# Multi-head attention followed by two mixture-of-experts layers over sixteen samples

A Trainium2 kernel in raw Bass, and a series of changes to it. Each change is traced through the code, then its result is given.

The kernel runs sixteen samples through an attention pipeline in steps `i`, with sample `i - 1` entering at step `i` and later stages working on earlier samples. The tensor engine forms scores for four groups of four heads in two alternating PSUM banks. The vector engine takes the maxima, the scalar engine writes the exponentials into `ps[0]` and `ps[1]`, and the tensor engine transposes them for the product with the values. Pool expands the queries and routes tokens with indirect DMAs, the SP queue loads and stores, and the two expert layers follow. Every order between engines is made by counted semaphores, such as `a_in_ps`, `top_ready`, `exp_done` and `pT_in_ps`, which advance by four per sample.

## The inputs

The reference program's inputs, by name, type and shape:

~~~text
x: float32 [16, 128, 128]
fside_BxSxS_0: float32 [16, 128, 128]
itok_B_18_1004: int32 [16]
itok_B_0_2: int32 [16]
L0_cond_Wq: float32 [128, 128]
L0_cond_bq: float32 [128]
L0_cond_Wk: float32 [128, 128]
L0_cond_bk: float32 [128]
L0_cond_Wv: float32 [128, 128]
L0_cond_bv: float32 [128]
L0_cond_Wo: float32 [128, 128]
L0_cond_bo: float32 [128]
L0_cond_b_prev: float32 [1, 1, 128]
L0_cond_b_self: float32 [1, 1, 128]
L0_ffn_gate_w: float32 [128, 24]
L0_ffn_gate_b: float32 [24]
L0_ffn_w1: float32 [24, 128, 512]
L0_ffn_b1: float32 [24, 512]
L0_ffn_w2: float32 [24, 512, 128]
L0_ffn_b2: float32 [24, 128]
L1_cond_W1: float32 [128, 32]
L1_cond_b1: float32 [32]
L1_cond_v: float32 [32]
L1_ffn_gate_w: float32 [8, 128]
L1_ffn_w_gate: float32 [8, 128, 176]
L1_ffn_w_up: float32 [8, 128, 176]
L1_ffn_w_down: float32 [8, 176, 128]
L1_ffn_sw_gate: float32 [128, 352]
L1_ffn_sw_up: float32 [128, 352]
L1_ffn_sw_down: float32 [352, 128]
~~~

## The kernel

This version passes the check below. Parts that the changes do not touch are left out, as marked.

~~~python
from contextlib import ExitStack
import concourse.bass as bass
from concourse import mybir
ALU = mybir.AluOpType
ACT = mybir.ActivationFunctionType
AX_X = mybir.AxisListType.X
F32 = mybir.dt.float32
BF16 = mybir.dt.bfloat16
I32 = mybir.dt.int32
U32 = mybir.dt.uint32
P = 128
B = 16
H = 16
DH = P // H
NG, NJ = 4, 4
SCALE = float(DH) ** -0.5
BIG = 1.0e30
E0, F0 = 24, 512
C0 = F0 // P
RUNS = B + 1
REGION = RUNS * P
RING = 4
PAD_TILES = RING - 1
ZERO_TILES = 12
MIN_TILES = B * P * 2 // P
MAX_TILES = B * P * 2 // P + E0 + PAD_TILES + 1
YROWS = MAX_TILES * P
E1, F1 = 8, 176
FS = 2 * F1
FR = F1 - P
NSH = [(0, 128), (128, 128), (256, 96)]
NS1 = len(NSH)
RW = P + 2
TILES1 = B * P * 2 // P + E1
RING1 = 10
FILL_TILES = 14
FILLS = 10
XS_TILES = FILLS * FILL_TILES
YS1 = B * P * 2
A1 = 32
ROUTE_SCALE = 2.5
BLK = 4
NB = B // BLK
W = BLK * P
def attention_moe_kernel(nc, a, out, at_dram, ids_dram, ys_dram, xs1_dram, ys1_dram):
    ctx = ExitStack()
    with ctx:
        def sb(name, shape, dt=F32):
            return ctx.enter_context(nc.sbuf_tensor(name, shape, dt))
        def bank(name):
            return ctx.enter_context(nc.psum_tensor(name, [P, 512], F32))
        def sem(name):
            return ctx.enter_context(nc.semaphore(name))
# ... lines 54 to 91 left out
        woT, boR = rest_w[:, 0:P], rest_w[:, P:2 * P]
        gate0 = rest_w[:, 2 * P:2 * P + E0]
        biasB = rest_w[:, 2 * P + E0:3 * P + 2 * E0]
        bv_col, b1_col = (rest_w[:, 3 * P + 2 * E0 + n:3 * P + 2 * E0 + n + 1] for n in range(2))
        cbias = sb("cbias", [P, 3])
        second_w = sb("second_w", [P, A1 + E1 + 2 * FS + P])
        w1c = second_w[:, 0:A1]
        gate1T = second_w[:, A1:A1 + E1]
        wsg, wsu = (second_w[:, A1 + E1 + n * FS:A1 + E1 + (n + 1) * FS] for n in range(2))
        vB = second_w[0:A1, A1 + E1 + 2 * FS:]
        wgu1 = sb("wgu1", [P, E1, 2 * F1])
        wda1 = sb("wda1", [P, E1, P])
        wdb1 = sb("wdb1", [FR, E1, P])
        wsd = sb("wsd", [P, len(NSH), P])
        xfT = [sb(f"xfT{i}", [P, 2 * P]) for i in range(2)]
        kA = sb("kA", [P, P])
        qb, prod = (sb(n, [P, P]) for n in ("qb", "prod"))
        valid = poolbias
        cself, cdiff = sb("cself", [P, 1]), sb("cdiff", [P, 1])
        qexp = [sb(f"qexp{i}", [P, H, P]) for i in range(2)]
        v_third = sb("v_third", [P, NJ, P])
        v_room = [qexp[0][:, NJ:2 * NJ, :], qexp[1][:, NJ:2 * NJ, :], v_third[:, :, :]]
        v32 = [t.rearrange("p j (a c) -> p (j a) c", c=32) for t in v_room]
        v_flat = [t.rearrange("p j c -> p (j c)") for t in v_room]
        oT = qexp[0][:, 2 * NJ:2 * NJ + 2, :].rearrange("p g q -> p (g q)")
        kexp = [t[:, 3 * NJ:4 * NJ, :] for t in qexp]
        rowmask = sb("rowmask", [P, NG])
        mx = sb("mx", [P, H])
        ntop = sb("ntop", [P, H])
        sm = sb("sm", [P, H])
        nself = [sb(f"nself{i}", [P, H]) for i in range(2)]
# ... lines 123 to 229 left out
        pool_const = sem("pool_const")
        dve_const = sem("dve_const")
        cb_in_ps = sem("cb_in_ps")
        cb_ready = sem("cb_ready")
        wog_ready = sem("wog_ready")
        s_in = [sem(f"s_in{i}") for i in range(2)]
        t_in_ps = sem("t_in_ps")
        a_in_ps = sem("a_in_ps")
        qb_ready = sem("qb_ready")
        t1_ready = sem("t1_ready")
        mid_in_ps = sem("mid_in_ps")
        mid_read = sem("mid_read")
        z_in_ps = sem("z_in_ps")
        kqv_in_ps = sem("kqv_in_ps")
        kT_ready = sem("kT_ready")
        kA_ready = sem("kA_ready")
        kexp_zeroed = sem("kexp_zeroed")
        rows_masked = sem("rows_masked")
        prod_ready = sem("prod_ready")
        qexp_pool = sem("qexp_pool")
        v_ready = sem("v_ready")
        shift_ready = sem("shift_ready")
        ws_ready = sem("ws_ready")
        top_ready = sem("top_ready")
        oT_ready = sem("oT_ready")
        v_zeroed = sem("v_zeroed")
        kexp_ready = sem("kexp_ready")
        exp_done = sem("exp_done")
        pT_in_ps = sem("pT_in_ps")
        pT_ready = sem("pT_ready")
        pv_done = sem("pv_done")
        att_ready = sem("att_ready")
# ... lines 262 to 336 left out
        VW = DH + 1
        ps_ks, ps_k = psY[:, 0:P], psY[:, P:2 * P]
        ps_self = psY[:, 2 * P:2 * P + H]
        ps_rank, ps_tot = (psY[:, 2 * P + H + E0 * k:2 * P + H + E0 * (k + 1)] for k in range(2))
# ... lines 341 to 347 left out
        def place(g, t):
            return 2 * NG * (g // 2) + 2 * t + g % 2
        FIRST_CONSTS = 8
        CONSTS = 17
        ALL_CONSTS = CONSTS + 20
        CHAIN_TYPES = 13
        STEPS = B + 6
        FRONT_PE, FRONT_ACT, BACK_PE, BACK_ACT, BACK_DVE = 3, 3, 5, 4, 5
        LOADS = 6
        def active(i, lag):
            return 0 <= i - lag < B
        def atleast(eng, s, v):
            if v > 0:
                eng.wait_ge(s, v)
        def carry(eng):
            eng.sem_inc(carried, 1)
        block = ctx.enter_context(nc.Block())
        @block.sync
        def _(sp):
            def load(i):
                atleast(sp, mid_in_ps, i - 1)
                sp.dma_start(xfT[i % 2][:, :], a["xfT"][i]).then_inc(s_in[i % 2], 16)
# ... lines 370 to 386 left out
            def store(b):
                sp.wait_ge(a_ready, b + 1)
                sp.dma_start(at_dram[b], a_all[:, b, :]).then_inc(a_stored, 16)
            def keep_w2(e):
                for k in range(e, e + 2):
                    sp.dma_start(w2_all[:, k, :], a["L0_ffn_w2"][k]).then_inc(w2_in, 16)
            for i in range(4, LOADS):
                keep_w2(2 * (i - 4))
            sp.dma_start(b2_all, a["L0_ffn_b2"].unsqueeze(0).broadcast_to([P, E0, P])).then_inc(biases_in, 16)
            sp.wait_ge(pool_const, ALL_CONSTS)
            xs1_t = xs1_dram.rearrange("(g m p) d -> g p m d", p=P, m=FILL_TILES)
            for i in range(LOADS, B):
                load(i)
                store(i - LOADS)
                keep_w2(2 * (i - 4))
                sp.dma_start(xs1_t[i - LOADS], fill[:, :].unsqueeze(1).broadcast_to([P, FILL_TILES, RW])).then_inc(filled, 16)
            ys_t = ys_dram.rearrange("(j p) d -> p j d", p=P)
            for b in range(B - LOADS, B):
                for j in range((b - B + LOADS) * ZERO_TILES, MAX_TILES, 3 * ZERO_TILES) if b < B - LOADS + 3 else ():
                    sp.dma_start(ys_t[:, j:j + ZERO_TILES, :], zrow[:, :].unsqueeze(1).broadcast_to([P, ZERO_TILES, P])).then_inc(zeroed, 16)
                store(b)
            sp.wait_ge(plan_ready, 1)
            nl = sp.value_load(rounds[0:1, 0:1], min_val=MIN_TILES // RING - 1, max_val=MAX_TILES // RING - 1)
            w1_d = a["L0_ffn_w1"]
            def load_tile(j, r, wait):
                if wait is not None:
                    sp.wait_ge(gelu_done, C0 * wait)
                e = sp.value_load(table_i[0:1, bass.ds(j, 1)], min_val=0, max_val=E0 - 1)
                sp.dma_start(w1[r][:, :], w1_d[bass.ds(e, 1)].rearrange("o d f -> (o d) f")).then_inc(tile_in[r], 16)
            ys_t = ys_dram.rearrange("(j p) d -> j p d", p=P)
            BEHIND = RING
            def send(j, r):
                sp.wait_ge(y_ready, j + 1)
                sp.dma_start(ys_t[bass.ds(j, 1)].rearrange("o p d -> (o p) d"), yb[r][:, :]).then_inc(y_out[r], 16)
            def loads_and_sends(n):
                for r in ring:
                    load_tile(RING * n + r, r, RING * n + (r - RING + 1))
                    if not isinstance(n, int) or RING * n + r >= BEHIND:
                        send(RING * n + (r - BEHIND), (r - BEHIND) % RING)
# ... lines 426 to 458 left out
        def _(pool):
            g = nc.gpsimd
            def select(t, op, pattern, base, mult, fill):
                return g.affine_select(out=t, in_=t, compare_op=op, fill=fill, base=base, pattern=pattern,
                                       channel_multiplier=mult)
            steps = [0]
            def done(ins):
                steps[0] += 1
                ins.then_inc(pool_const, 1)
                pool.wait_ge(pool_const, steps[0])
            done(g.memset(ident[:, :], 0.0))
            done(select(ident[:, :], ALU.not_equal, [[-1, P]], 0, 1, 1.0))
# ... lines 471 to 495 left out
                if i == 1:
                    for k in range(2):
                        done(g.iota(rows[k][:, :, P:P + 1].bitcast(U32), pattern=[[2 * P, B], [0, 1]], base=k, channel_multiplier=2))
                    done(g.memset(fill[:, :], 0.0))
                    done(g.iota(fill[:, P:P + 1].bitcast(U32), pattern=[[0, 1]], base=YS1, channel_multiplier=1))
                    for t in range(8):
                        done(g.memset(pow8[0:1, t:t + 1], float(8 ** t)))
                    done(g.iota(region1[:, :], pattern=[[REGION, E1]], base=0, channel_multiplier=0, allow_small_or_imprecise_dtypes=True))
                    done(g.iota(held1[:, :], pattern=[[REGION, E1]], base=0, channel_multiplier=0, allow_small_or_imprecise_dtypes=True))
                    assert steps[0] == ALL_CONSTS
            def expand(b):
                if b == 0:
                    pool.wait_ge(rows_masked, 1)
                    pool.wait_ge(chain_c, 7)
                atleast(pool, a_in_ps, 4 * (b - 1))
                pool.wait_ge(qb_ready, b + 1)
                g.tensor_tensor(qexp[b % 2][:, 0:NJ, :], qb[:, :].unsqueeze(1).broadcast_to([P, NJ, P]),
                                headmask[:, :].unsqueeze(2).broadcast_to([P, NJ, P]), ALU.mult).then_inc(qexp_pool, 1)
            def send_tokens(b):
                pool.wait_ge(slots_ready, b + 1)
                g.tensor_copy(slots[:, b, :], slotf[:, b, :]).then_inc(slots_cast, 1)
                pool.wait_ge(slots_cast, b + 1)
                if b == 0:
                    pool.wait_ge(listed, 16 * (RUNS * E0 // (P // 2) + 1))
                for k in range(2):
                    g.indirect_dma_start(ids_dram.rearrange("r (t o) -> (r t) o", o=1), bass.IndirectOffsetOnAxis(ap=slots[:, b, k:k + 1], axis=0),
                                         tok[:, b:b + 1], None).then_inc(scattered, 16)
            for i in range(1, STEPS + 1):
                if active(i, 7):
                    send_tokens(i - 7)
                if active(i, 1):
                    expand(i - 1)
                second_layer_constants(i - 1)
            pool.wait_ge(plan_ready, 1)
            pool.wait_ge(scattered, 32 * B)
            g.indirect_dma_start(tile_ids[:, :], None, ids_dram,
                                 bass.IndirectOffsetOnAxis(ap=tile_list[:, 0:1], axis=0)).then_inc(rows_in, 16)
            def gather_tile(j, r, wait):
                if wait is not None:
                    pool.wait_ge(xT_in_ps, wait)
                g.tensor_copy(row_r[r][:, :], tile_rows[:, bass.ds(j, 1)]).then_inc(copied, 1)
                pool.wait_ge(copied, j + 1)
                carry(pool)
                g.indirect_dma_start(xt[r][:, :], None, at_dram.rearrange("b t d -> (b t) d"),
                                     bass.IndirectOffsetOnAxis(ap=row_r[r][:, 0:1], axis=0)).then_inc(xt_in[r], 16)
            pool.wait_ge(rows_ready, 1)
            pool.wait_ge(a_stored, 16 * B)
            for r in ring:
                gather_tile(r, r, None)
            nl = pool.value_load(rounds[0:1, 0:1], min_val=MIN_TILES // RING - 1, max_val=MAX_TILES // RING - 1)
            with pool.Fori(1, nl + 1) as n:
                for r in ring:
                    gather_tile(RING * n + r, r, RING * n + (r - RING + 1))
            gather_tile(RING * nl + RING, 0, RING * nl + 1)
            for r in ring:
                pool.wait_ge(y_out[r], 16)
            pool.wait_ge(yslot_ready, 1)
            for r in ring:
                pool.wait_ge(y_out[r], nl * 16 + 16)
            carry(pool)
            def collect(k):
                if k >= 2:
                    pool.wait_ge(x2_ready, k - 1)
                for t in range(BLK):
                    for s, y in ((0, y1), (1, y2)):
                        n = 2 * (BLK * k + t) + s
                        g.indirect_dma_start(y[k % 2][:, t, :], None, ys_dram,
                                             bass.IndirectOffsetOnAxis(ap=yslot[:, n:n + 1], axis=0)).then_inc(gathered[k % 2], 16)
            def send_rows(k):
                pool.wait_ge(b_act, BACK_ACT * k + 3)
                pool.wait_ge(b_dve, BACK_DVE * k + 5)
                for t in range(BLK):
                    b = BLK * k + t
                    for s in range(2):
                        g.indirect_dma_start(xs1_dram, bass.IndirectOffsetOnAxis(ap=places1[:, b, s:s + 1], axis=0),
                                             rows[s][:, b, :], None).then_inc(rows_sent, 16)
# ... lines 572 to 577 left out
            for j in range(TILES1):
                r = j % RING1
                pool.wait_ge(yb1_ready, j + 1)
                pool.wait_ge(xt1_in[r], 16 * (j // RING1 + 1))
                g.indirect_dma_start(ys1_dram, bass.IndirectOffsetOnAxis(ap=xt1[r][:, P:P + 1].bitcast(U32), axis=0),
                                     yb1[r][:, :], None, bounds_check=YS1 - 1, oob_is_err=False).then_inc(y1_sent[r], 16)
        @block.tensor
        def _(pe):
# ... lines 586 to 590 left out
            def scores(b, g):
                if not 0 <= b < B:
                    return
                if g == 0:
                    pe.wait_ge(qexp_pool, b + 1)
                    pe.wait_ge(kexp_ready, b + 1)
                atleast(pe, exp_done, 4 * b + (g - 1))
                pe.matmul(psA[g % 2][:, :], qexp[b % 2][:, g, :], kexp[b % 2].rearrange("p g k -> p (g k)"), start=True, stop=True).then_inc(a_in_ps, 1)
            def turned_weights(b, g):
                if not 0 <= b < B:
                    return
                pe.wait_ge(exp_done, 4 * b + (g + 1))
                atleast(pe, pT_ready, 4 * b + (g - 1))
                for j in range(NJ):
                    m = pe.transpose(psT[g % 2][:, j * P:(j + 1) * P], ps[g % 2][:, j, :], ident[:, :])
                m.then_inc(pT_in_ps, 1)
            def weighted_values(b, g):
# ... lines 608 to 610 left out
                if g == 0:
                    pe.wait_ge(v_ready, b + 1)
                    atleast(pe, oT_ready, b)
                a, o = g // 2, g % 2
                for t in range(NG):
                    at = 32 * place(g, t) - 16 * o
                    m = pe.matmul(psO[32 * t:32 * (t + 1), a * P:(a + 1) * P], v_flat[b % 3][:, at:at + 32],
# ... lines 618 to 703 left out
            def transpose_tile(j, r, n):
                pe.wait_ge(xt_in[r], 16 * (n + 1))
                pe.transpose(banks[4 + r % 2][:, 0:P], xt[r][:, :], ident[:, :]).then_inc(xT_in_ps, 1)
            def up(j, r, n, first):
                pe.wait_ge(tile_in[r], 16 * (n + 1))
                pe.wait_ge(xT_ready, j + 1)
                for c in range(C0):
                    if not first or r > 0:
                        pe.wait_ge(gelu_done, C0 * (j - 1) + (c + 1))
                    pe.matmul(banks[c][:, 0:P], w1[r][:, c * P:(c + 1) * P], xT[r % 2][:, :], start=True, stop=True).then_inc(hid_in_ps, 1)
            def down(j, r):
                e = pe.value_load(table_i[0:1, bass.ds(j, 1)], min_val=0, max_val=E0 - 1)
                for c in range(C0):
                    pe.wait_ge(gelu_done, C0 * j + (c + 1))
                    m = pe.matmul(banks[6 + r % 2][:, 0:P], hT[r % 2][:, c, :],
                                  w2_all[:, bass.ds(e, 1), c * P:(c + 1) * P].rearrange("p o d -> p (o d)"), start=(c == 0), stop=(c == C0 - 1))
                m.then_inc(t_in_ps, 1)
# ... lines 721 to 800 left out
            def shared_down(k):
                acc = pr[k % 2]
                pe.wait_ge(hsh_ready, NS1 * (k + 1))
                pe.wait_ge(b_act, BACK_ACT * k + 3)
                for t in range(BLK):
                    for c, (f, m) in enumerate(NSH):
                        y = pe.matmul(acc[:, t * P:(t + 1) * P], hsh[c][0:m, t * P:(t + 1) * P], wsd[0:m, c, :], start=(c == 0), stop=(c == NS1 - 1))
                y.then_inc(out_acc, 1)
# ... lines 809 to 821 left out
            def expert(j):
                if words[j // 8] is None:
                    words[j // 8] = pe.value_load(words1[0:1, j // 8:j // 8 + 1], min_val=0, max_val=8 ** 8 - 1)
                return (words[j // 8] // 8 ** (j % 8)) % 8
            def turn_tile1(j):
                r = j % RING1
                pe.wait_ge(xt1_in[r], 16 * (j // RING1 + 1))
                if j >= 2:
                    pe.wait_ge(xT1_ready, j - 1)
                pe.transpose(banks[j % 2][:, 0:P], xt1[r][:, 0:P], ident[:, :]).then_inc(xT1_in_ps, 1)
            def up1(j):
                e = expert(j)
                pe.wait_ge(xT1_ready, j + 1)
                if j >= 2:
                    pe.wait_ge(ht1_ready, j - 1)
                pe.matmul(banks[2 + j % 2][:, 0:2 * F1], xT1[j % 2][:, :], wgu1[:, bass.ds(e, 1), :].rearrange("p o f -> p (o f)"),
                          start=True, stop=True).then_inc(gu1_in_ps, 1)
            def turn_hidden1(j):
                pe.wait_ge(ht1_ready, j + 1)
                if j >= 2:
                    pe.wait_ge(hT1_ready, j - 1)
                for c in range(2):
                    m = pe.transpose(banks[4 + j % 2][:, c * P:(c + 1) * P], ht1[j % 2][:, c * P:(c + 1) * P], ident[:, :])
                m.then_inc(hT1_in_ps, 1)
# ... lines 846 to 866 left out
        def _(act):
            s = nc.scalar
            def weights(b, g):
                if not 0 <= b < B:
                    return
                act.wait_ge(top_ready, 4 * b + (g + 1))
                atleast(act, pT_in_ps, 4 * b + (g - 1))
                for t in range(NG):
                    h = place(g, t)
                    m = s.activation(ps[g % 2][:, t, :], psA[g % 2][:, t * P:(t + 1) * P], ACT.Exp, bias=ntop[:, h:h + 1])
                m.then_inc(exp_done, 1)
            def keep_turned(b, g):
                if not 0 <= b < B:
                    return
                act.wait_ge(pT_in_ps, 4 * b + (g + 1))
                atleast(act, pv_done, 4 * b + (g - 1))
                s.activation(pT[g % 2][:, :], psT[g % 2][:, :], ACT.Identity).then_inc(pT_ready, 1)
            for i in range(1, STEPS):
                weights(i - 3, 3)
                if active(i, 3):
                    act.wait_ge(shift_ready, i - 2)
                    atleast(act, att_ready, i - 4)
                    s.activation(ws[(i - 3) % 2][:, :], sm[:, :], ACT.Exp).then_inc(ws_ready, 1)
                keep_turned(i - 3, 2)
                weights(i - 2, 0)
                if active(i, 1):
                    if i == 1:
                        act.wait_ge(v_zeroed, 3)
                        act.wait_ge(chain_c, 4)
                    act.wait_ge(z_in_ps, i)
                    atleast(act, pv_done, 4 * (i - 3))
                    s.activation(v32[(i - 1) % 3][:, :, 0:VW], ps_v1, ACT.Identity, scale=keymask[:, i - 1:i]).then_inc(v_ready, 1)
                keep_turned(i - 3, 3)
                weights(i - 2, 1)
                if active(i, 1):
                    if i == 1:
                        act.wait_ge(cb_ready, 1)
                    act.wait_ge(q_in_ps, i)
                    atleast(act, qexp_pool, i - 1)
                    atleast(act, prod_ready, i - 1)
                    s.activation(qb[:, :], ps_q, ACT.Identity, bias=cbias[:, 2:3]).then_inc(qb_ready, 1)
                keep_turned(i - 2, 0)
                if active(i, 3):
                    act.wait_ge(pv_done, 4 * (i - 2))
                    atleast(act, mid_in_ps, i - 1)
                    s.activation(oT, psO[:, 0:2 * P], ACT.Identity).then_inc(oT_ready, 1)
                if active(i, 4):
                    if i == 4:
                        act.wait_ge(w_rest, 16 * 2)
                    act.wait_ge(att_in_ps, i - 3)
                    atleast(act, kqv_in_ps, i - 1)
                    s.activation(attT[i % 2][:, :], ps_att, ACT.Identity, bias=bv_col).then_inc(attT_ready, 1)
                weights(i - 2, 2)
                keep_turned(i - 2, 1)
            act.wait_ge(chain_l, 5 * B)
            s.activation(eg[:, :], gap[:, :], ACT.Exp).then_inc(gap_exp, 1)
            act.wait_ge(gap_exp, 1)
            s.activation(gelu_warm[:, :], eg[:, 0:1], ACT.Gelu)
            act.wait_ge(plan_ready, 1)
            nl = act.value_load(rounds[0:1, 0:1], min_val=MIN_TILES // RING - 1, max_val=MAX_TILES // RING - 1)
            def round_of_tiles(n, first):
                for r in ring:
                    j = RING * n + r
                    for c in range(C0):
                        act.wait_ge(hid_in_ps, C0 * j + (c + 1))
                        if c == 0:
                            if not first or r >= 2:
                                act.wait_ge(t_in_ps, RING * n + (r - 1))
                        s.activation(hT[r % 2][:, c, :], banks[c][:, 0:P], ACT.Gelu,
                                     bias=w1[r][:, F0 + c:F0 + c + 1]).then_inc(gelu_done, 1)
# ... lines 937 to 966 left out
            def shared(k, c):
                n, m = NS1 * k + c, NSH[c][1]
                act.wait_ge(gu_in_ps, n + 1)
                if n >= 2:
                    act.wait_ge(hsh_ready, n - 1)
                s.activation(sg[n % 2][0:m, :], (banks[2] if c != 1 else pc[k % 2])[0:m, :], ACT.Silu).then_inc(silu_done, 1)
# ... lines 973 to 993 left out
        def _(dve):
            v = nc.vector
            class Chain:
                def __init__(self, s, per):
                    self.s, self.per, self.k, self.base = s, per, 0, 0
                def start(self, b):
                    self.base, self.k = self.per * b, 0
                def add(self, ins):
                    self.k += 1
                    assert self.k <= self.per
                    ins.then_inc(self.s, 1)
                def link(self, ins):
                    self.add(ins)
                    dve.wait_ge(self.s, self.base + self.k)
                def join(self):
                    dve.wait_ge(self.s, self.base + self.k)
            cc = Chain(chain_c, 26)
            cc.start(0)
            v.memset(ps_v1[:, :, DH:VW], 1.0).then_inc(dve_const, 1)
            for t in v32:
                v.memset(t, 0.0).then_inc(v_zeroed, 1)
            for t in kexp:
                v.memset(t, 0.0).then_inc(kexp_zeroed, 1)
            dve.wait_ge(pool_const, FIRST_CONSTS)
            v.tensor_copy(ind_order[:, :].rearrange("p (a t g) -> p t a g", a=2, g=2), ind[:, :].rearrange("p (t a g) -> p t a g", a=2, g=2)).then_inc(dve_const, 1)
            dve.wait_ge(w_att, 16 * 2)
            dve.wait_ge(cb_in_ps, 1)
            v.tensor_tensor(cbias[:, 0:1], psY[:, 0:1], cols[:, 2:3], ALU.add)
            v.tensor_tensor(cbias[:, 1:2], psY[:, 1:2], cols[:, 2:3], ALU.add)
            v.tensor_tensor(cbias[:, 2:3], psY[:, 2:3], cols[:, 3:4], ALU.add).then_inc(cb_ready, 1)
            dve.wait_ge(cb_ready, 1)
            cc.add(v.tensor_tensor(cdiff[:, :], cbias[:, 1:2], cbias[:, 0:1], ALU.subtract))
            cc.link(v.tensor_copy(lens[:, :], lens_i))
            cc.add(v.tensor_scalar(haslen[:, :], lens[:, :], 1.0, -1.0, ALU.is_ge, ALU.mult))
            cc.add(v.tensor_scalar(keymask[:, :], lens[:, :], iota_p[:, 0:1], None, ALU.is_gt))
            cc.link(v.tensor_reduce(rowmask[:, :], ind[:, :].rearrange("p (g j) -> p g j", g=NG), AX_X, ALU.add))
            v.tensor_scalar(rowmask[:, :], rowmask[:, :], 0.0, None, ALU.is_gt).then_inc(rows_masked, 1)
            cc.add(v.tensor_tensor(valid[:, 0:2, :], iota_k[:, :].unsqueeze(1).broadcast_to([P, 2, P]),
                                   lens[:, 0:2].unsqueeze(2).broadcast_to([P, 2, P]), ALU.is_lt))
            cc.link(v.tensor_reduce(headmask[:, :], ind[:, :].rearrange("p (g j) -> p j g", g=NG), AX_X, ALU.add))
            def types_constants():
                cc.link(v.tensor_copy(types[:, :], types_i))
                cc.add(v.tensor_tensor(valid[:, 2:, :], iota_k[:, :].unsqueeze(1).broadcast_to([P, B - 2, P]),
                                       lens[:, 2:].unsqueeze(2).broadcast_to([P, B - 2, P]), ALU.is_lt))
                cc.add(v.tensor_scalar(is_pre[:, :], types[:, :], 0.0, None, ALU.is_equal))
                cc.link(v.tensor_scalar(is_post[:, :], types[:, :], 1.0, None, ALU.is_equal))
                cc.link(v.tensor_tensor(tmp_b[:, :], is_pre[:, :], is_post[:, :], ALU.add))
                cc.link(v.tensor_scalar(is_cloze[:, :], tmp_b[:, :], -1.0, 1.0, ALU.mult, ALU.add))
                assert cc.k == CHAIN_TYPES
                cc.add(v.tensor_scalar(tmp_c[:, 0:1], iota_p[:, 0:1], 1.0, None, ALU.add))
                cc.link(v.tensor_scalar(tmp_c[:, 1:2], iota_p[:, 0:1], -1.0, float(P), ALU.mult, ALU.add))
                cc.link(v.tensor_scalar(count[:, :], is_cloze[:, :], float(P - 1), None, ALU.mult))
                cc.link(v.scalar_tensor_tensor(out=count[:, :], in0=is_pre[:, :], scalar=tmp_c[:, 0:1], in1=count[:, :], op0=ALU.mult, op1=ALU.add))
                cc.link(v.scalar_tensor_tensor(out=count[:, :], in0=is_post[:, :], scalar=tmp_c[:, 1:2], in1=count[:, :], op0=ALU.mult, op1=ALU.add))
            cq, cn, cm, cl, cr = (Chain(x, y) for x, y in ((chain_q, 1), (chain_n, 3), (chain_m, 4), (chain_l, 5), (chain_r, 3)))
            hd = lambda t: t.rearrange("p (h d) -> p h d", h=H)
            def below_maximum(b, g):
                if not 0 <= b < B:
                    return
                ofg = lambda t: t[:, :].rearrange("p (a t o) -> p a o t", a=2, t=NG)[:, g // 2, g % 2, :]
                view = psA[g % 2][:, :].rearrange("p (t k) -> p t k", t=NG)
                if g == 0:
                    cm.start(b)
                dve.wait_ge(a_in_ps, 4 * b + (g + 1))
                atleast(dve, exp_done, 4 * b + (g - 1))
                cm.link(v.tensor_reduce(ofg(mx), view, AX_X, ALU.max, negate=True))
                v.tensor_tensor(ofg(ntop), ofg(mx), ofg(nself[b % 2]), ALU.min).then_inc(top_ready, 1)
            def attended(i):
# ... lines 1062 to 1074 left out
                if active(i, 3):
                    cn.join()
                    atleast(dve, att_in_ps, b - 1)
                    v.tensor_tensor(hd(att[b % 2][:, :]), hd(t2[:, :]), rec[:, :].unsqueeze(2).broadcast_to([P, H, DH]), ALU.mult).then_inc(att_ready, 1)
            def pick_stages(b):
                lg = a_lg[:, b, P:P + E0]
# ... lines 1081 to 1083 left out
                cl.add(v.max_index(topi[:, :], top8[:, :], lg))
                cl.link(v.tensor_tensor(gap[:, b:b + 1], top8[:, 1:2], top8[:, 0:1], ALU.subtract))
                cl.link(v.tensor_copy(topf[:, :], topi[:, 0:2]))
                cl.link(v.tensor_tensor(onehot[:, b, :, :], iota_e[:, :].unsqueeze(1).broadcast_to([P, 2, E0]),
                                        topf[:, :].unsqueeze(2).broadcast_to([P, 2, E0]), ALU.is_equal))
                v.tensor_tensor(picked[b % 2][:, :], onehot[:, b, 0, :], onehot[:, b, 1, :], ALU.add).then_inc(picks_ready, 1)
            for i in range(1, STEPS):
                if 1 <= i - 1 <= B + 2:
                    attended(i - 1)
                below_maximum(i - 2, 0)
                if active(i, 6):
                    pick_stages(i - 6)
                below_maximum(i - 2, 1)
                if active(i, 3):
                    b = i - 3
                    dve.wait_ge(ws_ready, b + 1)
                    v.tensor_tensor(hd(t1[:, :]), hd(ps_vs[b % 2]), ws[b % 2][:, :].unsqueeze(2).broadcast_to([P, H, DH]), ALU.mult).then_inc(t1_ready, 1)
                if active(i, 1):
                    cq.start(i - 1)
                    dve.wait_ge(kqv_in_ps, i)
                    cq.add(v.tensor_tensor(cself[:, :], cdiff[:, :], ps_k[:, 0:1], ALU.subtract))
                    v.scalar_tensor_tensor(out=kA[:, :], in0=ps_k, scalar=ps_k[:, 0:1], in1=valid[:, i - 1, :],
                                           op0=ALU.subtract, op1=ALU.mult).then_inc(kA_ready, 1)
                if i == 4:
                    v.tensor_copy(wog[:, P:P + E0], ps_wog)
                    v.tensor_tensor(biasB[:, P:P + E0], ps_lb, biasB[:, P:P + E0], ALU.add).then_inc(wog_ready, 1)
                    dve.wait_ge(wog_ready, 1)
                if active(i, 5):
                    dve.wait_ge(kqv_in_ps, i)
                    v.tensor_tensor(a_lg[:, i - 5, :], ps_a, biasB, ALU.add).then_inc(a_ready, 1)
                if active(i, 6):
                    cr.start(i - 6)
                    dve.wait_ge(kqv_in_ps, i)
                    cr.add(v.tensor_tensor(rank[:, :], ps_rank, held[:, :], ALU.add))
                    cr.add(v.tensor_tensor(held[:, :], ps_tot, held[:, :], ALU.add))
                if active(i, 1):
                    cq.join()
                    dve.wait_ge(qb_ready, i)
                    atleast(dve, mid_in_ps, i - 1)
                    v.scalar_tensor_tensor(out=prod[:, :], in0=ps_ks, scalar=cself[:, 0:1], in1=qb[:, :],
                                           op0=ALU.add, op1=ALU.mult).then_inc(prod_ready, 1)
                below_maximum(i - 2, 2)
                if active(i, 6):
                    cr.join()
                    cr.link(v.tensor_tensor(rsel[:, :, :], onehot[:, i - 6, :, :], rank[:, :].unsqueeze(1).broadcast_to([P, 2, E0]), ALU.mult))
                    v.tensor_reduce(slotf[:, i - 6, :], rsel[:, :, :], AX_X, ALU.add).then_inc(slots_ready, 1)
                below_maximum(i - 2, 3)
                if active(i, 2):
                    atleast(dve, ws_ready, i - 2)
                    dve.wait_ge(top_ready, 4 * (i - 1))
                    v.tensor_tensor(sm[:, :], ntop[:, :], nself[i % 2][:, :], ALU.subtract).then_inc(shift_ready, 1)
                if active(i, 1):
                    b = i - 1
                    if i == 1:
                        dve.wait_ge(kexp_zeroed, 2)
                    atleast(dve, a_in_ps, 4 * (b - 1))
                    dve.wait_ge(kA_ready, i)
                    for n in range(NG):
                        own = slice(32 * n, 32 * (n + 1))
                        m = v.tensor_copy(kexp[b % 2][own, n, :], kA[own, :])
                    m.then_inc(kexp_ready, 1)
                if i == 1:
                    types_constants()
                    dve.wait_ge(pool_const, CONSTS)
            ct = Chain(chain_t, 40)
            ct.start(0)
            cr.start(B - 1)
            cr.k = 3
            cr.join()
            ct.link(v.scalar_tensor_tensor(out=nti[:, :], in0=held[:, :], scalar=float(P - 1), in1=region_of[:, :], op0=ALU.add, op1=ALU.subtract))
            ct.link(v.tensor_scalar(nti[:, :], nti[:, :], 7, None, ALU.arith_shift_right))
            ct.link(v.tensor_copy(ntf[:, :], nti[:, :]))
            ct.link(v.tensor_tensor_scan(incl[:, :], ones_e[:, :], ntf[:, :], 0.0, ALU.mult, ALU.add))
            ct.add(v.tensor_tensor(excl[:, :], incl[:, :], ntf[:, :], ALU.subtract))
            ct.link(v.tensor_scalar(below[:, :], incl[:, :], iota_p[:, 0:1], None, ALU.is_le))
            ct.add(v.tensor_reduce(ej[:, :], below[:, :], AX_X, ALU.add))
            ct.link(v.tensor_tensor(under[:, :], below[:, :], incl[:, :], ALU.mult))
            ct.link(v.tensor_reduce(tj[:, :], under[:, :], AX_X, ALU.max))
            ct.link(v.tensor_tensor(tj[:, :], iota_p[:, :], tj[:, :], ALU.subtract))
            ct.link(v.scalar_tensor_tensor(out=tj[:, :], in0=ej[:, :], scalar=float(RUNS), in1=tj[:, :], op0=ALU.mult, op1=ALU.add))
            ct.add(v.tensor_scalar(table[:, 0:1], ej[:, :], float(E0 - 1), None, ALU.min))
# ... lines 1165 to 1174 left out
            ct.link(v.tensor_tensor(g2[:, :], g1[:, :], eg[:, :], ALU.mult))
            ct.link(v.scalar_tensor_tensor(out=ybase[:, :], in0=excl[:, :], scalar=float(P), in1=region_of[:, :], op0=ALU.mult, op1=ALU.subtract))
            ct.link(v.tensor_tensor(ysel[:, :, :, :].rearrange("p b k e -> p (b k) e"), onehot[:, :, :, :].rearrange("p b k e -> p (b k) e"),
                                    ybase[:, :].unsqueeze(1).broadcast_to([P, 2 * B, E0]), ALU.mult))
            ct.link(v.tensor_reduce(yoff[:, :, :].rearrange("p b k -> p (b k)"), ysel[:, :, :, :].rearrange("p b k e -> p (b k) e"), AX_X, ALU.add))
            ct.link(v.tensor_tensor(yslotf[:, :, :], slotf[:, :, :], yoff[:, :, :], ALU.add))
# ... lines 1181 to 1185 left out
            def take_xT(j, r, first):
                dve.wait_ge(xT_in_ps, j + 1)
                if not first or j >= 2:
                    dve.wait_ge(hid_in_ps, C0 * (j - 1))
                v.tensor_copy(xT[r % 2][:, :], banks[4 + r % 2][:, 0:P]).then_inc(xT_ready, 1)
            def take_y(j, r, n):
                e = dve.value_load(table_i[0:1, bass.ds(j, 1)], min_val=0, max_val=E0 - 1)
                dve.wait_ge(t_in_ps, j + 1)
                atleast(dve, y_out[r], 16 * n)
                v.tensor_tensor(yb[r][:, :], banks[6 + r % 2][:, 0:P], b2_all[:, bass.ds(e, 1), :].rearrange("p o d -> p (o d)"),
                                ALU.add).then_inc(y_ready, 1)
            def round_of_tiles(n):
                first = isinstance(n, int) and n == 0
                for r in ring:
                    j = RING * n + r
                    take_xT(j + 1, (r + 1) % RING, first)
                    if r > 0 or not first:
                        take_y(j - 1, (r - 1) % RING, n - 1 if r == 0 else n)
# ... lines 1204 to 1215 left out
            dve.wait_ge(ht1_zero, 2)
            across = lambda t: t[:, :].unsqueeze(1).broadcast_to([P, B, P])
            along = lambda t: t[:, :].unsqueeze(2).broadcast_to([P, B, P])
            cx.link(v.tensor_tensor(poolbias[:, :, :], across(prebias), along(is_pre), ALU.mult))
            for mask, kind in ((postbias, is_post), (clozebias, is_cloze)):
                cx.link(v.tensor_tensor(term, across(mask), along(kind), ALU.mult))
                cx.link(v.tensor_tensor(poolbias[:, :, :], poolbias[:, :, :], term, ALU.add))
            def mixing(k):
                blk = slice(BLK * k, BLK * (k + 1))
                dve.wait_ge(gathered[k % 2], 16 * 2 * BLK * (k // 2 + 1))
                dve.wait_ge(xr_in[k % 2], 16 * (k // 2 + 1))
# ... lines 1227 to 1238 left out
            def cond(k, stage):
                bp, ba = BACK_PE * k, BACK_ACT * k
                c, d = pc[k % 2], pd[k % 2]
                blk = slice(BLK * k, BLK * (k + 1))
                if stage == 1:
                    dve.wait_ge(f_pe, FRONT_PE * k + 3)
                    cx.link(v.tensor_tensor(ms[:, :, :], c[:, :].rearrange("p (b l) -> p b l", b=BLK), poolbias[:, blk, :], ALU.add))
                    v.tensor_reduce(nm[:, :], ms[:, :, :], AX_X, ALU.max, negate=True).then_inc(f_dve, 1)
                if stage == 2:
                    dve.wait_ge(f_act, FRONT_ACT * k + 3)
                    cx.link(v.tensor_tensor(sc_[:, :], psum_[:, :], count[:, blk], ALU.mult))
                    cx.link(v.reciprocal(rs_[:, :], sc_[:, :]))
                    v.tensor_tensor(pn[:, :, :], pe_[:, :, :], rs_[:, :].unsqueeze(2).broadcast_to([P, BLK, P]), ALU.mult).then_inc(b_dve, 1)
                if stage == 3:
                    dve.wait_ge(b_pe, bp + 4)
# ... lines 1254 to 1259 left out
                    v.tensor_tensor(ls10[:, :, E1:E1 + 2], top1[:, :, 0:2], top1[:, :, 0:1].broadcast_to([P, BLK, 2]), ALU.subtract)
                    v.tensor_tensor(ls10[:, :, 0:E1], l8[:, :, :], top1[:, :, 0:1].broadcast_to([P, BLK, E1]), ALU.subtract).then_inc(b_dve, 1)
                    cx.join()
                    cx.link(v.tensor_copy(topf1[:, :, :], topi1[:, :, 0:2]))
# ... lines 1264 to 1291 left out
            def shared(k, c):
                n, m = NS1 * k + c, NSH[c][1]
                dve.wait_ge(silu_done, n + 1)
                if k > 0:
                    dve.wait_ge(out_acc, k)
                v.tensor_tensor(hsh[c][0:m, :], sg[n % 2][0:m, :], (banks[3] if c != 1 else pd[k % 2])[0:m, :], ALU.mult).then_inc(hsh_ready, 1)
            def shared_sum(k):
                blk = slice(BLK * k, BLK * (k + 1))
                dve.wait_ge(out_acc, k + 1)
                v.tensor_tensor(x2[:, blk, :], pr[k % 2][:, :].rearrange("p (b d) -> p b d", b=BLK), x2[:, blk, :], ALU.add).then_inc(shared_in, 1)
# ... lines 1302 to 1338 left out
            def turned1(j):
                dve.wait_ge(xT1_in_ps, j + 1)
                if j >= 2:
                    dve.wait_ge(gu1_in_ps, j - 1)
                v.tensor_copy(xT1[j % 2][:, :], banks[j % 2][:, 0:P]).then_inc(xT1_ready, 1)
            def hidden1(j):
                dve.wait_ge(silu1_done, j + 1)
                if j >= 2:
                    dve.wait_ge(hT1_in_ps, j - 1)
                v.tensor_tensor(ht1[j % 2][:, 0:F1], sg1[j % 2][:, :], banks[2 + j % 2][:, F1:2 * F1], ALU.mult).then_inc(ht1_ready, 1)
            def result1(j):
                r = j % RING1
                dve.wait_ge(y1_in_ps, j + 1)
                if j >= RING1:
                    dve.wait_ge(y1_sent[r], 16 * (j // RING1))
                dve.wait_ge(xt1_in[r], 16 * (j // RING1 + 1))
                v.tensor_scalar(yb1[r][:, :], banks[6 + j % 2][:, 0:P], xt1[r][:, P + 1:P + 2], None, ALU.mult).then_inc(yb1_ready, 1)
# ... lines 1356 to 1371 left out
_INS = ['x', 'xfT', 'first_w', 'ints', 'rest_w', 'second_w', 'wgu1', 'wsd', 'L0_cond_Wo', 'L0_ffn_w1', 'L0_ffn_w2', 'L0_ffn_b2', 'L1_ffn_w_down']
def kernel(**inputs):
# ... lines 1374 to 1400 left out
    for name in _INS:
        v = _np.ascontiguousarray(laid[name])
        arrays[f"in_{name}_dram"] = v
        aps[name] = nc.dram_tensor(f"in_{name}_dram", v.shape, _mybir.dt.from_np(v.dtype), kind="ExternalInput").ap()
    out = nc.dram_tensor("out_0_dram", (B, P, P), F32, kind="ExternalOutput").ap()
    at = nc.dram_tensor("attention_output", (B, P, P), F32, kind="Internal").ap()
    ids = nc.dram_tensor("expert_tokens", (E0 * RUNS, P), F32, kind="Internal").ap()
    ys = nc.dram_tensor("expert_outputs", (YROWS, P), F32, kind="Internal").ap()
    xs1 = nc.dram_tensor("layer1_rows", (XS_TILES * P, RW), F32, kind="Internal").ap()
    ys1 = nc.dram_tensor("layer1_outputs", (YS1, P), F32, kind="Internal").ap()
# ... lines 1411 to 1414 left out
~~~

## The check

Each version is built for the chip and then run in the instruction-level simulator with its race detector on. The run must end, and the outputs must be finite and agree with the reference within bounds. A version can fail by a data race (a PSUM bank conflict among them), a semaphore race, a deadlock, NaN or inf, wrong values, a read of memory that it has not written, or a refusal by the build. The simulator fills memory that was never written with NaN and refuses most reads of bytes that still belong to an earlier tile.

## Change 1, to the kernel above

~~~diff
--- before.py
+++ after.py
@@ -906,6 +906,7 @@
                     atleast(act, prod_ready, i - 1)
                     s.activation(qb[:, :], ps_q, ACT.Identity, bias=cbias[:, 2:3]).then_inc(qb_ready, 1)
                 keep_turned(i - 2, 0)
+                weights(i - 2, 2)
                 if active(i, 3):
                     act.wait_ge(pv_done, 4 * (i - 2))
                     atleast(act, mid_in_ps, i - 1)
~~~

The change adds a call of `weights(i - 2, 2)` to the scalar engine's step, right after `keep_turned(i - 2, 0)`, and keeps the later call. Two things are to be checked: whether each value of `exp_done` that `scores`, `turned_weights` and `below_maximum` wait for still stands for the group they mean, and whether `ps[0]` is rewritten only after `turned_weights` has read it.

`weights(b, g)` increments `exp_done` once, on the last of its four activations. The waits count 4 per sample: `scores(1, 0)` and `turned_weights(0, 2)` want 3, and `turned_weights(0, 3)` wants 4. With two calls for group 2, the second brings `exp_done` to 4 while `weights(0, 3)`, a call of step 3, is not yet issued. Value 4 stands for the wrong group, and `turned_weights(0, 3)` may transpose `ps[1]` too early.

That count goes wrong only when the second call ends, and its first write is already at fault. In step 2 neither `active(i, 3)` nor `active(i, 4)` holds, so the two calls of `weights(0, 2)` stand back to back and both write `ps[0]`. The second waits for `top_ready` 3 and `pT_in_ps` 1, which the first had already passed. `turned_weights(0, 2)` would make `pT_in_ps` 3, so its read is not awaited either. The two writes of `ps[0]` thus have no order: a data race.

Verdict: it fails with a data race.

Result: the version failed with a data race.

~~~text
RaceCondition: Single-core race (core 0)
WRITE(ps0) without proper synchronization with prior op WRITE(ps0) which is Activation instruction #14, but this WRITE is only synchronized with Activation instructions through #12.
Prior Instruction I-5310 : ACT Activation wait:S[pT_in_ps]>=1 out=[dt.float32@ps0_set:[[512, 128], [1, 128]]] in=[dt.float32@bank2_set:[[512, 128], [1, 128]], dt.float32@ntop_set+8:[[16, 128], [1, 1]], 1, 0] func=ActivationFunctionType.Exp 
Current Instruction I-5316 : ACT Activation wait:S[pT_in_ps]>=1 out=[dt.float32@ps0_set:[[512, 128], [1, 128]]] in=[dt.float32@bank2_set:[[512, 128], [1, 128]], dt.float32@ntop_set+8:[[16, 128], [1, 1]], 1, 0] func=ActivationFunctionType.Exp 
~~~

## Change 2, to the kernel above

This one passes the check and is taken as given; a later change starts from it.

~~~diff
--- before.py
+++ after.py
@@ -508,6 +508,9 @@
                     pool.wait_ge(rows_masked, 1)
                     pool.wait_ge(chain_c, 7)
                 atleast(pool, a_in_ps, 4 * (b - 1))
+                pool.wait_ge(kA_ready, b + 1)
+                g.tensor_tensor(kexp[b % 2], kA[:, :].unsqueeze(1).broadcast_to([P, NG, P]),
+                                rowmask[:, :].unsqueeze(2).broadcast_to([P, NG, P]), ALU.mult).then_inc(kexp_ready, 1)
                 pool.wait_ge(qb_ready, b + 1)
                 g.tensor_tensor(qexp[b % 2][:, 0:NJ, :], qb[:, :].unsqueeze(1).broadcast_to([P, NJ, P]),
                                 headmask[:, :].unsqueeze(2).broadcast_to([P, NJ, P]), ALU.mult).then_inc(qexp_pool, 1)
@@ -906,6 +909,7 @@
                     atleast(act, prod_ready, i - 1)
                     s.activation(qb[:, :], ps_q, ACT.Identity, bias=cbias[:, 2:3]).then_inc(qb_ready, 1)
                 keep_turned(i - 2, 0)
+                weights(i - 2, 2)
                 if active(i, 3):
                     act.wait_ge(pv_done, 4 * (i - 2))
                     atleast(act, mid_in_ps, i - 1)
@@ -916,7 +920,6 @@
                     act.wait_ge(att_in_ps, i - 3)
                     atleast(act, kqv_in_ps, i - 1)
                     s.activation(attT[i % 2][:, :], ps_att, ACT.Identity, bias=bv_col).then_inc(attT_ready, 1)
-                weights(i - 2, 2)
                 keep_turned(i - 2, 1)
             act.wait_ge(chain_l, 5 * B)
             s.activation(eg[:, :], gap[:, :], ACT.Exp).then_inc(gap_exp, 1)
@@ -1132,16 +1135,6 @@
                     atleast(dve, ws_ready, i - 2)
                     dve.wait_ge(top_ready, 4 * (i - 1))
                     v.tensor_tensor(sm[:, :], ntop[:, :], nself[i % 2][:, :], ALU.subtract).then_inc(shift_ready, 1)
-                if active(i, 1):
-                    b = i - 1
-                    if i == 1:
-                        dve.wait_ge(kexp_zeroed, 2)
-                    atleast(dve, a_in_ps, 4 * (b - 1))
-                    dve.wait_ge(kA_ready, i)
-                    for n in range(NG):
-                        own = slice(32 * n, 32 * (n + 1))
-                        m = v.tensor_copy(kexp[b % 2][own, n, :], kA[own, :])
-                    m.then_inc(kexp_ready, 1)
                 if i == 1:
                     types_constants()
                     dve.wait_ge(pool_const, CONSTS)
~~~

## Change 3, on top of change 2

~~~diff
--- before.py
+++ after.py
@@ -909,7 +909,6 @@
                     atleast(act, prod_ready, i - 1)
                     s.activation(qb[:, :], ps_q, ACT.Identity, bias=cbias[:, 2:3]).then_inc(qb_ready, 1)
                 keep_turned(i - 2, 0)
-                weights(i - 2, 2)
                 if active(i, 3):
                     act.wait_ge(pv_done, 4 * (i - 2))
                     atleast(act, mid_in_ps, i - 1)
@@ -920,6 +919,7 @@
                     act.wait_ge(att_in_ps, i - 3)
                     atleast(act, kqv_in_ps, i - 1)
                     s.activation(attT[i % 2][:, :], ps_att, ACT.Identity, bias=bv_col).then_inc(attT_ready, 1)
+                weights(i - 2, 2)
                 keep_turned(i - 2, 1)
             act.wait_ge(chain_l, 5 * B)
             s.activation(eg[:, :], gap[:, :], ACT.Exp).then_inc(gap_exp, 1)
@@ -1015,8 +1015,6 @@
             v.memset(ps_v1[:, :, DH:VW], 1.0).then_inc(dve_const, 1)
             for t in v32:
                 v.memset(t, 0.0).then_inc(v_zeroed, 1)
-            for t in kexp:
-                v.memset(t, 0.0).then_inc(kexp_zeroed, 1)
             dve.wait_ge(pool_const, FIRST_CONSTS)
             v.tensor_copy(ind_order[:, :].rearrange("p (a t g) -> p t a g", a=2, g=2), ind[:, :].rearrange("p (t a g) -> p t a g", a=2, g=2)).then_inc(dve_const, 1)
             dve.wait_ge(w_att, 16 * 2)
@@ -1105,6 +1103,7 @@
                     cq.start(i - 1)
                     dve.wait_ge(kqv_in_ps, i)
                     cq.add(v.tensor_tensor(cself[:, :], cdiff[:, :], ps_k[:, 0:1], ALU.subtract))
+                    atleast(dve, kexp_ready, i - 1)
                     v.scalar_tensor_tensor(out=kA[:, :], in0=ps_k, scalar=ps_k[:, 0:1], in1=valid[:, i - 1, :],
                                            op0=ALU.subtract, op1=ALU.mult).then_inc(kA_ready, 1)
                 if i == 4:
~~~

The change puts `weights(i - 2, 2)` back after the `attT` activation, drops the memsets of `kexp`, and makes the vector engine wait on `kexp_ready` before it writes `kA`. Two things are to be checked: whether Pool's product writes every element of `kexp` that `scores` reads, and whether `expand` can raise `kexp_ready` to `i - 1` without anything the vector engine issues after that wait.

Pool's product writes `kexp[b % 2]` over 128 partitions and `NG` = 4 blocks of 128, which are the 512 columns that `scores` reads as `"p g k -> p (g k)"`. Where `rowmask` is 0.0 it stores a zero, so nothing is skipped. `scores(b, 0)` waits for `kexp_ready` at `b + 1`, raised by that product. No read therefore meets the memsets' bytes, and the version it starts from no longer waits on `kexp_zeroed`.

At step `i` the new wait wants `kexp_ready` at `i - 1`. Earlier in that step `below_maximum(i - 2, 0)` waited for `a_in_ps` at `4 * (i - 2) + 1`, the increment of `scores(i - 2, 0)`, which had itself waited for `kexp_ready` at `i - 1`. The new wait is thus already met, and in step 1 `atleast` skips it.

`weights(i - 2, 2)` stands where the kernel above has it. The `kA_ready` at `i` that Pool waits for is raised ahead of `below_maximum(i - 2, 2)`, and the vector engine's own wait for `qb_ready` at `i` stands ahead of it too, so `expand(i - 1)` needs nothing from that call and no circle closes.

Verdict: it passes the check.

Result: the version passed the check.

## Change 4, on top of change 3

~~~diff
--- before.py
+++ after.py
@@ -243,7 +243,6 @@
         kqv_in_ps = sem("kqv_in_ps")
         kT_ready = sem("kT_ready")
         kA_ready = sem("kA_ready")
-        kexp_zeroed = sem("kexp_zeroed")
         rows_masked = sem("rows_masked")
         prod_ready = sem("prod_ready")
         qexp_pool = sem("qexp_pool")
@@ -909,6 +908,7 @@
                     atleast(act, prod_ready, i - 1)
                     s.activation(qb[:, :], ps_q, ACT.Identity, bias=cbias[:, 2:3]).then_inc(qb_ready, 1)
                 keep_turned(i - 2, 0)
+                weights(i - 2, 2)
                 if active(i, 3):
                     act.wait_ge(pv_done, 4 * (i - 2))
                     atleast(act, mid_in_ps, i - 1)
~~~

The change deletes the semaphore `kexp_zeroed` and adds a call of `weights(i - 2, 2)` after `keep_turned(i - 2, 0)`, keeping the call after the `attT` activation. Two things are to be checked: whether no remaining line uses `kexp_zeroed`, and whether `exp_done` advances by four per sample, as the waits in `scores`, `turned_weights` and `below_maximum` count it.

In the version it starts from, the memsets that raised `kexp_zeroed` and the copies behind `dve.wait_ge(kexp_zeroed, 2)` are both gone. Only the declaration remained, so deleting it takes nothing from a running line.

`exp_done` rises once per call of `weights`. For sample 0 the calls give 1, 2, 3, then 4 from the repeated group 2, and 5 from `weights(0, 3)`. `scores(1, 1)` waits for 4 before it overwrites `psA[1]`, so it could do so before `weights(0, 3)` has read that bank.

The repeated call breaks before it raises 4. In step 2 the `oT` and `attT` activations are inactive, so its four writes of `ps[0][:, t, :]` directly follow the first call's four. It waits for `top_ready` 3 and `pT_in_ps` 1. The former comes from `below_maximum(0, 2)`, which stands behind a wait for `qb_ready` 2 and reaches back no further along the scalar queue than that `qb` activation; the latter comes from group 0. Neither covers the first call, so `ps[0]` is written twice without order: a data race.

Verdict: it fails with a data race.

Result: the version failed with a data race.

~~~text
RaceCondition: Single-core race (core 0)
WRITE(ps0) without proper synchronization with prior op WRITE(ps0) which is Activation instruction #14, but this WRITE is only synchronized with Activation instructions through #12.
Prior Instruction I-5342 : ACT Activation wait:S[pT_in_ps]>=1 out=[dt.float32@ps0_set:[[512, 128], [1, 128]]] in=[dt.float32@bank2_set:[[512, 128], [1, 128]], dt.float32@ntop_set+8:[[16, 128], [1, 1]], 1, 0] func=ActivationFunctionType.Exp 
Current Instruction I-5348 : ACT Activation wait:S[pT_in_ps]>=1 out=[dt.float32@ps0_set:[[512, 128], [1, 128]]] in=[dt.float32@bank2_set:[[512, 128], [1, 128]], dt.float32@ntop_set+8:[[16, 128], [1, 1]], 1, 0] func=ActivationFunctionType.Exp 
~~~
